# A change to a kernel

A Trainium2 kernel in Tile for eight cores. Each change is traced through the code before it is run; then its result is given, and at the end why.

## The reference

~~~python
import numpy as np
import jax
import jax.numpy as jnp
def _softmax(x, axis=-1):
    return jax.nn.softmax(x, axis=axis)
def _gelu(x):
    return jax.nn.gelu(x, approximate=True)
def _silu(x):
    return jax.nn.silu(x)
def _sigmoid(x):
    return jax.nn.sigmoid(x)
def _layernorm(x, axis=-1, eps=1e-05):
    m = jnp.mean(x, axis=axis, keepdims=True)
    v = jnp.var(x, axis=axis, keepdims=True)
    return (x - m) / jnp.sqrt(v + eps)
def _scatter_add(tgt, idx, src, axis=0):
    return tgt.at[idx].add(src)
def _segment_sum(src, seg, n):
    return jax.ops.segment_sum(src, seg, n)
kernel_name = 'mk_rec_standalone_d1_rec_r8_cb001e'
def setup_float32(seed: int=0):
    np.random.seed(seed)
    _w = jnp.asarray
    def _rec_inputs():
        import jax
        import jax.numpy as jnp
        _rk = jax.random.key(0)
        r_inputs = -0.000849101 + 1.0004 * jax.random.normal(jax.random.fold_in(_rk, 1), (512, 39, 16), jnp.float32)
        return r_inputs
    r_inputs = _rec_inputs()
    def _L0_rec_setup():
        import jax, jax.numpy as jnp
        import numpy as np
        B, F0, D = (256, 39, 16)
        LAYER_SIZES = [128, 128, 128]
        key = jax.random.key(0)
        ks = jax.random.split(key, 1 + 2 * len(LAYER_SIZES))
        inputs = jax.random.normal(ks[0], (B, F0, D), dtype=jnp.float32)
        out = {'inputs': inputs}
        field_nums = [F0]
        for i, size in enumerate(LAYER_SIZES):
            fk = field_nums[-1]
            fan_in = F0 * fk
            scale = np.sqrt(2.0 / (fan_in + size)).astype(np.float32)
            out[f'w{i}'] = jax.random.normal(ks[1 + 2 * i], (F0, fk, size), dtype=jnp.float32) * scale
            out[f'b{i}'] = jnp.zeros((size,), dtype=jnp.float32)
            field_nums.append(size // 2)
        return out
    _L0_rec_all = _L0_rec_setup()
    _L0_rec_in = {k: v for k, v in _L0_rec_all.items() if k in ('w0', 'w1', 'w2', 'b0', 'b1', 'b2')}
    del _L0_rec_all
    return {'r_inputs': r_inputs, 'L0_rec_w0': _L0_rec_in['w0'], 'L0_rec_w1': _L0_rec_in['w1'], 'L0_rec_w2': _L0_rec_in['w2'], 'L0_rec_b0': _L0_rec_in['b0'], 'L0_rec_b1': _L0_rec_in['b1'], 'L0_rec_b2': _L0_rec_in['b2']}
def reference_float32(r_inputs, L0_rec_w0, L0_rec_w1, L0_rec_w2, L0_rec_b0, L0_rec_b1, L0_rec_b2):
    import jax
    import jax.numpy as jnp
    def _L0_rec_ref(inputs, w0, w1, w2, b0, b1, b2):
        import jax, jax.numpy as jnp
        import numpy as np
        B, F0, D = (256, 39, 16)
        LAYER_SIZES = [128, 128, 128]
        x0 = inputs
        xk = inputs
        params = [(w0, b0), (w1, b1), (w2, b2)]
        n_layers = len(params)
        direct = []
        for idx, (W, b) in enumerate(params):
            z = jnp.einsum('bhd,bkd,hks->bsd', x0, xk, W) + b[None, :, None]
            z = jax.nn.relu(z)
            if idx != n_layers - 1:
                half = z.shape[1] // 2
                xk = z[:, :half, :]
                direct.append(z[:, half:, :])
            else:
                direct.append(z)
        logit = jnp.sum(jnp.concatenate(direct, axis=1), axis=-1)
        return logit
    y = _L0_rec_ref(r_inputs, L0_rec_w0, L0_rec_w1, L0_rec_w2, L0_rec_b0, L0_rec_b1, L0_rec_b2)
    return y
_drawn_inputs = setup_float32
def setup_float32(seed=0):
    import zlib
    import numpy as np
    out = dict(_drawn_inputs(seed))
    spreads = {'L0_rec_b0': (0.0, 0.1), 'L0_rec_b1': (0.0, 0.1), 'L0_rec_b2': (0.0, 0.1)}
    factors = {}
    for name, (base, spread) in spreads.items():
        noise = np.random.default_rng([zlib.crc32(name.encode()), seed]).standard_normal(out[name].shape)
        drawn = base * np.exp(spread * noise) if base else spread * noise
        out[name] = jnp.asarray(drawn.astype(out[name].dtype))
    for name, factor in factors.items():
        out[name] = (out[name] * factor).astype(out[name].dtype)
    return out
def setup_inputs():
    return {k: jnp.asarray(v).astype(jnp.bfloat16) for k, v in setup_float32(0).items()}
def reference(**inputs):
    out = reference_float32(**{k: v.astype(jnp.float32) for k, v in inputs.items()})
    return jax.tree.map(lambda v: v.astype(jnp.bfloat16), out)
~~~

## The kernel

This version passes the check below.

~~~python
from contextlib import ExitStack
import concourse.bass as bass
import ml_dtypes
import numpy as np
from concourse import mybir
BF = mybir.dt.bfloat16
F32 = mybir.dt.float32
ALU = mybir.AluOpType
ACTF = mybir.ActivationFunctionType
AX = mybir.AxisListType
EQ = ALU.is_equal
BLOC = 64
NC = 4
NS = 12
NB = BLOC // NC
N = NB * 16
H = BLOC // 2
FIELDS = [list(range(a, a + 15, 2)) for a in (0, 1, 16, 17)] + [list(range(31, 39))]
XA, XB = 0, 2
def pair4(p, g):
    if p < 112:
        return 32 + p // 16, 2 * (p % 16) + g
    e, i = divmod(p - 112, 7)
    return 32 + i, 32 + (i + 2 * e + g) % 7
def input_shard_spec():
    return {"r_inputs": (("core_a", "core_b", "hbm"), None, None)}
def tables():
    tab, tab2 = np.zeros((39, 7, 128), np.float32), np.zeros((49, 5, 128), np.float32)
    for p in range(128):
        kl, h8 = divmod(p, 8)
        for g in range(2):
            tab[2 * kl + g, XA + g, p] = 1
        for t in range(5):
            tab[FIELDS[t][h8], XB + t, p] = t < 4 or h8 > 0
        for g in range(2 * (p < 126)):
            i, j = pair4(p, g)
            tab2[i, 0, p] = tab2[j, 1 + g, p] = 1
            if j >= 32:
                tab2[7 * (i - 32) + j - 32, 3 + g, p] = tab2[7 * (j - 32) + i - 32, 3 + g, p] = 1
    return [t.reshape(len(t), -1).astype(ml_dtypes.bfloat16) for t in (tab, tab2)]
def kernel(tc, ins, outs):
    nc = tc.nc
    x, out = ins["r_inputs"], outs[0]
    w0, w1, w2 = ins["L0_rec_w0"], ins["L0_rec_w1"], ins["L0_rec_w2"]
    bs = [ins["L0_rec_b0"], ins["L0_rec_b1"], ins["L0_rec_b2"]]
    t1, t2 = tables()
    tab_d = nc.inline_tensor(t1)
    tab2_d = nc.inline_tensor(t2)
    with tc.sbuf_pool(name="c", bufs=1) as cp, tc.sbuf_pool(name="zp", bufs=6) as zp, \
            tc.tile_pool(name="dr", bufs=1, space=bass.MemoryType.DRAM) as dr, \
            tc.tile_pool(name="pz", bufs=3, space=bass.MemoryType.PSUM) as pz, \
            tc.tile_pool(name="pb", bufs=4, space=bass.MemoryType.PSUM) as pb, \
            tc.tile_pool(name="ps", bufs=1, space=bass.MemoryType.PSUM) as ps, \
            tc.manual_schedule():
        xA = cp.tile([128, NB, 16], BF, name="xA")
        xB = cp.tile([128, NB, 16], BF, name="xB")
        tab = cp.tile([128, 7 * 128], BF, name="tab")
        tab2 = cp.tile([128, 5 * 128], BF, name="tab2")
        spr = cp.tile([128, 4, 16, 8], BF, name="spr")
        xs = dr.tile([42, H * 16], BF, name="xs")
        w0s = cp.tile([128, 5, 2, 128], BF, name="w0s")
        wT = cp.tile([128, 2, 128], BF, name="wT")
        w4p = [cp.tile([128, 2, 128], BF, name=f"w4p{i}") for i in range(2)]
        w0c = cp.tile([128, 3, 128], BF, name="w0c")
        w4 = cp.tile([128, 2, 128], BF, name="w4")
        bb = cp.tile([128, 3], BF, name="bb")
        bias = cp.tile([128, 3], F32, name="bias")
        wl = [cp.tile([128, 5, 4, 128], BF, name=f"wl{i}") for i in range(2)]
        xb = cp.tile([128, 2, 5, 2 * N], BF, name="xb")
        xa = cp.tile([128, 2, 2, 2 * N], BF, name="xa")
        y4 = cp.tile([128, 2, 2 * N], BF, name="y4")
        a4 = cp.tile([128, 2, 2, 2 * N], BF, name="a4")
        r = [cp.tile([128, BLOC, 16], BF, name=f"r{i}") for i in range(3)]
        xk = [cp.tile([128, 2, 4, 2 * N], BF, name=f"xk{i}") for i in range(2)]
        S = [cp.tile([128, 192], BF, name=f"S{i}") for i in range(3)]
        one = cp.tile([128, 1], BF, name="one")
        ident = cp.tile([128, 128], BF, name="ident")
        idm = cp.tile([128, 16, 8], BF, name="idm")
        mask = cp.tile([128, 1], F32, name="mask")
        pre = cp.tile([1, 1], BF, name="pre")
        idmf = idm[:].rearrange("p k h -> p (k h)")
        def cols(c):
            return slice(c * N, (c + 1) * N)
        def at(tile, s, c):
            return tile[:, c // 2, s, (c % 2) * N:(c % 2 + 1) * N]
        def fields(w, t):
            f = FIELDS[t]
            return w[f[0]:f[-1] + 1:f[1] - f[0]]
        def ldw0(eng, t):
            if t in (1, 3):
                eng.dma_start(out=w0s[:, t, 1], in_=fields(w0, t)[:, 1:32:2, :].rearrange("h k s -> k h s"))
            else:
                eng.dma_start(out=w0s[:, t].rearrange("p g s -> p (g s)"),
                              in_=fields(w0, t)[:, 0:32, :].rearrange("h (k g) s -> k h (g s)", g=2))
        def ldwT(eng, i):
            eng.dma_start(out=wT[:, i], in_=w0[1:32:2, 16 * i:16 * i + 15:2, :])
        def ldw(eng, i, t):
            eng.dma_start(out=wl[i][:, t].rearrange("p g s -> p (g s)"),
                          in_=fields((w1, w2)[i], t).rearrange("h (k g) s -> k h (g s)", g=4))
        lo, hi, both = slice(0, N), slice(N, 2 * N), slice(0, 2 * N)
        def zero_fill(eng, t):
            eng.memset(t.bitcast(F32), 0.0)
        def ldbias(eng, i):
            eng.dma_start(out=bb[:, i:i + 1], in_=bs[i][:].rearrange("(s o) -> s o", o=1))
        nc.vector.memset(one[:], 1.0)
        zero_fill(nc.gpsimd, xA[:].rearrange("p b d -> p (b d)"))
        zero_fill(nc.vector, tab[:])
        zero_fill(nc.vector, xB[:].rearrange("p b d -> p (b d)"))
        zero_fill(nc.vector, tab2[:])
        zero_fill(nc.vector, w0c[:].rearrange("p g s -> p (g s)"))
        nc.sync.dma_start(out=xA[0:39], in_=x[0:NB].rearrange("b h d -> h b d"))
        nc.sync.dma_start(out=tab[0:39], in_=tab_d[:, :])
        nc.sync.dma_start(out=tab2[0:49], in_=tab2_d[:, :])
        nc.sync.dma_start(out=xB[0:39], in_=x[NB:H].rearrange("b h d -> h b d"))
        ldw0(nc.sync, 0)
        ldw0(nc.sync, 2)
        nc.sync.dma_start(out=xs[0:39].rearrange("h (b d) -> h b d", d=16), in_=x[H:].rearrange("b h d -> h b d"))
        ldw0(nc.sync, 1)
        ldw0(nc.sync, 3)
        nc.sync.dma_start(out=xs[39:42].rearrange("h (b d) -> h b d", d=16), in_=x[H:, 32:35].rearrange("b h d -> h b d"))
        nc.gpsimd.dma_start(out=w4p[0][0:112].rearrange("p g s -> p (g s)"), in_=w0[32:39, 0:32, :].rearrange("i (m g) s -> i m (g s)", g=2))
        nc.gpsimd.affine_select(out=ident[:], in_=one[:].to_broadcast([128, 128]), pattern=[[-1, 128]], base=0,
                                channel_multiplier=1, compare_op=EQ, fill=0.0)
        for g in range(2):
            nc.gpsimd.dma_start(out=w4p[1][0:112, g], in_=w0[g:32:2, 32:39, :].rearrange("m i s -> i m s"))
        nc.gpsimd.dma_start(out=w0c[0:49, 1], in_=w0[32:39, 32:39, :])
        ldwT(nc.gpsimd, 0)
        ldwT(nc.gpsimd, 1)
        ldbias(nc.gpsimd, 0)
        for t in range(4):
            ldw(nc.gpsimd, 0, t)
        ldbias(nc.gpsimd, 1)
        ldbias(nc.gpsimd, 2)
        zero_fill(nc.vector, y4[96:128, 1])
        zero_fill(nc.vector, a4[96:128, 1].rearrange("p g n -> p (g n)"))
        for t in S:
            zero_fill(nc.vector, t[:])
        nc.scalar.activation(pre[:], one[0:1, :], ACTF.Relu)
        nc.scalar.copy(spr[:], ident[:].rearrange("p (k g) -> p g k", g=4)[:, :, 0:16].unsqueeze(3).to_broadcast([128, 4, 16, 8]))
        nc.vector.tensor_copy(idm[:, :, 1:8], ident[:].rearrange("p (k h) -> p k h", h=8)[:, :, 1:8])
        nc.vector.memset(idm[:, :, 0], 0.0)
        with nc.allow_low_precision("0/1"):
            nc.vector.tensor_reduce(mask[:], idmf, AX.X, ALU.max)
        def busy(n):
            pw = ps.tile([128, 512], F32, name="s")
            for _ in range(n):
                nc.tensor.matmul(pw[:], one[:].to_broadcast([128, 128]), one[:].to_broadcast([128, 512]), start=True, stop=True)
        busy(6)
        def rep(us, q, dst, copy, tab=tab):
            w = q.stop - q.start
            p = pb.tile([128, 512], F32, name="pb")
            for i, u in enumerate(us):
                nc.tensor.matmul(p[:, i * w:(i + 1) * w], tab[:, u:u + 128],
                                 (xB if q.start else xA)[:].rearrange("p b d -> p (b d)"), start=True, stop=True)
            copy(dst, p[:, 0:len(us) * w] if len(us) == 1 else p[:].rearrange("p (u n) -> p u n", u=len(us)))
        act, dve = nc.scalar.copy, nc.vector.tensor_copy
        def rep_xa(c, copy):
            rep((128 * XA, 128 * (XA + 1)), cols(c), at(xa, slice(0, 2), c), copy)
        def rep_xb(c, t, copy):
            rep((128 * (XB + t), 128 * (XB + t + 2)), cols(c), at(xb, slice(t, t + 3, 2), c), copy)
        def rep_x4(c, copy):
            rep((128 * (XB + 4),), cols(c), at(xb, 4, c), copy)
        def rep_y4(c, copy):
            rep((0,), cols(c), y4[:, c // 2, half(c)], copy, tab2)
        def rep_a4(c, copy):
            rep((128, 256), cols(c), at(a4, slice(0, 2), c), copy, tab2)
        def half(c):
            return slice((c % 2) * N, (c % 2 + 1) * N)
        def mult(eng, dst, a, b):
            eng.tensor_tensor(dst, a, b, op=ALU.mult)
        def prod0(p, q, part, eng):
            n = q.stop - q.start
            b, a = xb[:, p, :, q], xa[:, p, :, q]
            zt = zp.tile([128, 2, 2, n] if part == 0 else [128, 2, n], BF, name=f"z{min(part, 1)}_{n}")
            if part == 0:
                mult(eng, zt[:], b[:, 0:3:2].unsqueeze(2).to_broadcast([128, 2, 2, n]), a.unsqueeze(1).to_broadcast([128, 2, 2, n]))
                return [(w0s[:, 2 * i, g], zt[:, i, g]) for i in range(2) for g in range(2)]
            if part == 1:
                mult(eng, zt[:], b[:, 1:4:2], a[:, 1:2].to_broadcast([128, 2, n]))
                return [(w0s[:, 2 * i + 1, 1], zt[:, i]) for i in range(2)]
            mult(eng, zt[:], y4[:, p, q].unsqueeze(1).to_broadcast([128, 2, n]), a4[:, p, :, q])
            return [(w4[:, g], zt[:, g]) for g in range(2)]
        def prod(li, p, q, g0, ng, eng=None):
            n = q.stop - q.start
            t = slice(0, 4) if eng is None else slice(4, 5)
            nt = t.stop - t.start
            zt = zp.tile([128, ng, nt, n], BF, name=f"zt{ng}_{nt}_{n}")
            mult(eng or nc.vector, zt[:], xb[:, p, t, q].unsqueeze(1).to_broadcast([128, ng, nt, n]),
                 xk[li - 1][:, p, g0:g0 + ng, q].unsqueeze(2).to_broadcast([128, ng, nt, n]))
            return [(wl[li - 1][:, t.start + u, g0 + g], zt[:, g, u]) for g in range(ng) for u in range(nt)]
        def mm(z, pairs, first=False, last=False, q=slice(0, None)):
            for i, (w, m) in enumerate(pairs):
                nc.tensor.matmul(z, w, m[:, q], start=first and i == 0, stop=last and i == len(pairs) - 1)
        def relu(z, li, c, n=1):
            nc.scalar.activation(r[li][:, c * NB:(c + n) * NB].rearrange("p b d -> p (b d)"), z[:], ACTF.Relu, bias=bias[:, li:li + 1])
        def spread(li, c, gs=range(4), eng=nc.sync):
            for g in gs:
                eng.dma_start(out=xk[li][:, c // 2, g, half(c)], in_=r[li][g:64:4, c * NB:(c + 1) * NB].rearrange("p b d -> p (b d)").unsqueeze(1).to_broadcast([16, 8, N]))
        def zero():
            return pz.tile([128, N], F32, name="z")
        def dsum(li, c, b0=0):
            lo = 64 if li < 2 else 0
            q = slice(c * NB + b0, c * NB + NB)
            with nc.allow_low_precision("f32 sum of 16, rounded once to the output type"):
                nc.vector.tensor_reduce(S[li][lo:128, q], r[li][lo:128, q], AX.X, ALU.add)
        def asum(li, b):
            lo = 64 if li < 2 else 0
            with nc.allow_low_precision("f32 sum of 16, rounded once to the output type"):
                nc.scalar.activation(r[li][lo:, b], r[li][lo:, b], ACTF.Relu, accum_out=S[li][lo:, b:b + 1])
        def asums(n):
            for _ in range(n):
                asum(*sums.pop(0))
        def drop_spare(i):
            nc.scalar.activation(wl[i][:, 4], wl[i][:, 4], ACTF.Copy, scale=mask[:])
        sums = [(0, b) for b in range(NB, BLOC)] + [(1, b) for b in range(NB, 2 * NB)]
        def spread_pe(c, i, copy):
            p = pb.tile([128, 512], F32, name="pb")
            for g in range(2):
                nc.tensor.matmul(p[:, g * N:(g + 1) * N], spr[:, 2 * i + g].rearrange("p k h -> p (k h)"),
                                 r[0][:, c * NB:(c + 1) * NB].rearrange("p b d -> p (b d)"), start=True, stop=True)
            if i:
                copy(xk[0][:, c // 2, 2 * i:2 * i + 2, half(c)], p[:].rearrange("p (u n) -> p u n", u=2))
            else:
                for g in range(2):
                    copy(xk[0][:, c // 2, g, half(c)], p[:, g * N:(g + 1) * N])
        rep_xb(0, 0, act)
        rep_xa(0, dve)
        rep_xb(0, 1, act)
        rep_y4(0, act)
        rep_a4(0, act)
        a0, a1, a2 = [prod0(0, lo, k, nc.vector) for k in range(3)]
        nc.vector.tensor_tensor(w0s[:, 0:3:2, 1], w0s[:, 0:3:2, 1], wT[:, 0:2], op=ALU.add)
        nc.vector.tensor_copy(bias[:, 0:1], bb[:, 0:1])
        p4 = pb.tile([128, 512], F32, name="pb")
        for i, (u, w) in enumerate(((ident[0:112], w4p[0][0:112]), (ident[0:112], w4p[1][0:112]), (tab2[:, 384:512], w0c[:, 1:3]), (tab2[:, 512:640], w0c[:, 0:2]))):
            nc.tensor.matmul(p4[:, 0:256], u, w.rearrange("p g s -> p (g s)"), start=i == 0, stop=i == 3)
        act(w4[:].rearrange("p g s -> p (g s)"), p4[:, 0:256])
        rep_xb(1, 0, act)
        z0 = zero()
        mm(z0[:], a0[0::2], first=True)
        rep_xa(1, act)
        rep_x4(0, dve)
        mm(z0[:], a2)
        mm(z0[:], a1)
        mm(z0[:], a0[1::2], last=True)
        relu(z0, 0, 0)
        rep_xb(1, 1, act)
        b0 = prod0(0, hi, 0, nc.vector)
        rep_y4(1, dve)
        b1 = prod0(0, hi, 1, nc.vector)
        z1 = zero()
        spread_pe(0, 0, act)
        rep_a4(1, act)
        mm(z1[:], b0, first=True)
        spread_pe(0, 1, act)
        rep_x4(1, act)
        nc.sync.dma_start(out=xa[:, 1].rearrange("p g n -> p (g n)"), in_=xs[0:32].rearrange("(k g) n -> k (g n)", g=2).unsqueeze(1).to_broadcast([16, 8, 4 * N]))
        for a in range(2):
            nc.sync.dma_start(out=xb[:, 1, 2 * a:2 * a + 2].rearrange("p g n -> p (g n)"), in_=xs[16 * a:16 * a + 16].rearrange("(h q) n -> h (q n)", q=2).unsqueeze(0).to_broadcast([16, 8, 4 * N]))
        v = xs[32:42]
        nc.sync.dma_start(out=y4[0:112, 1], in_=xs[32:39].unsqueeze(1).to_broadcast([7, 16, 2 * N]))
        nc.sync.dma_start(out=a4[0:112, 1].rearrange("p g n -> p (g n)"), in_=xs[0:32].rearrange("(m g) n -> m (g n)", g=2).unsqueeze(0).to_broadcast([7, 16, 4 * N]))
        nc.sync.dma_start(out=y4[112:126, 1], in_=xs[32:39].unsqueeze(0).to_broadcast([2, 7, 2 * N]))
        nc.sync.dma_start(out=a4[112:126, 1].rearrange("p g n -> p (g n)"), in_=bass.AP(v.tensor, v.offset, [[4 * N, 2], [2 * N, 7], [1, 4 * N]]))
        ldw(nc.sync, 0, 4)
        mm(z1[:], b1)
        e = [prod(1, 0, lo, 0, 1)]
        b2 = prod0(0, hi, 2, nc.vector)
        e += [prod(1, 0, lo, g, 1) for g in (1, 2)]
        zA = zero()
        mm(zA[:], e[0][:3], first=True)
        mm(z1[:], b2, last=True)
        mm(zA[:], e[0][3:])
        relu(z1, 0, 1)
        spread(0, 1)
        nc.sync.dma_start(out=xb[:, 1, 4], in_=xs[31:39].unsqueeze(0).to_broadcast([16, 8, 2 * N]))
        mm(zA[:], e[1])
        mm(zA[:], e[2])
        e4 = prod(1, 0, lo, 0, 2, nc.gpsimd) + prod(1, 0, lo, 2, 2, nc.gpsimd)
        asums(10)
        for c, q in ((2, lo), (3, hi)):
            k = [prod0(1, q, 0, nc.vector), prod0(1, q, 1, nc.gpsimd)]
            if c == 2:
                e = prod(1, 0, lo, 3, 1)
            k.append(prod0(1, q, 2, nc.vector))
            if c == 3:
                nc.vector.tensor_copy(bias[:, 1:3], bb[:, 1:3])
                ldw(nc.gpsimd, 1, 2)
                spread(0, 2, [3], nc.gpsimd)
            z = zero()
            for w in k:
                mm(z[:], w, first=w is k[0], last=w is k[2])
            relu(z, 0, c)
            if c == 2:
                mm(zA[:], e)
            spread(0, c, range(3 if c == 2 else 4))
            asums(6 if c == 2 else 3)
        mm(zA[:], e4, last=True)
        relu(zA, 1, 0)
        spread(1, 0, (0, 1))
        ldw(nc.sync, 1, 0)
        spread(1, 0, (2, 3))
        ldw(nc.sync, 1, 1)
        asums(9)
        sizes = (64, 32, 16, 16)
        mine = [cp.tile([k, 128], BF, name=f"mine{i}") for i, k in enumerate(sizes)]
        every = [cp.tile([k, 8, 128], BF, name=f"every{i}") for i, k in enumerate(sizes)]
        orow = out[:, :].rearrange("(r b) s -> b r s", r=8)
        stack = ExitStack()
        re = cp.tile([128, NB, 16], BF, name="re")
        Se = cp.tile([128, 16], BF, name="Se")
        def send(cc, i, tp, b0, n, c0):
            act(mine[i][:], tp[0:n, 0:128])
            sem = cc.sems[i]
            inc = cc.remote_dma_broadcast_einops(every[i][:], mine[i][:], remote_sem=sem, repeat="R p f -> S p R f")
            cc.wait_inc(sem, inc, acquire=[every[i][:]])
            nc.sync.dma_start(out=orow[b0:b0 + n, :, c0:c0 + 128], in_=every[i][:])
        def flip(li, b0, n, tp, c0):
            lo = 64 if li < 2 else 0
            nc.tensor.matmul(tp[:, c0:c0 + 128 - lo], S[li][:, b0:b0 + 128], ident[:, lo:128], start=True, stop=True)
        seq = [(1, 1), (1, 2), (1, 3), (2, 0), (2, 1), (2, 2), (2, 3)]
        dsums = [[], [(1, 0)], [], [(1, 2)], [(1, 3)], [(2, 0), (2, 1)], [(2, 2)]]
        for n, (li, c) in enumerate(seq):
            z = zero()
            late = n == 1
            if n < 6:
                w = []
                for g in (0, 2) if n < 3 else (0,):
                    w += prod(li, c // 2, half(c), g, 2 if n < 3 else 4, nc.gpsimd)
                if n < 2:
                    ldw(nc.gpsimd, 1, 3 + n)
            if n == 3:
                dsum(0, 0)
            e = [prod(li, c // 2, half(c), g, 1 if late else 2) for g in (range(4) if late else (0, 2))]
            for k in dsums[n]:
                dsum(*k)
            if n == 6:
                break
            if n == 3:
                e[0] = [e[0][i] for i in (0, 2, 3, 4, 6, 7, 1, 5)]
            mm(z[:], e[0], first=True)
            if n == 5:
                tp = ps.tile([128, 512], F32, name="s")
                flip(0, 0, 64, tp, 0)
                flip(1, 0, 64, tp, 64)
                cc = stack.enter_context(tc.collective(replica_groups=[list(range(8))], shared_outs=[e[:] for e in every], sems=4))
                send(cc, 0, tp, 0, 64, 0)
                w6 = prod(2, 1, hi, 0, 2, nc.gpsimd)
                mm(z[:], e[1][:6])
                e[1] = e[1][6:]
                tp = ps.tile([128, 512], F32, name="s")
                flip(2, 0, 32, tp, 0)
                send(cc, 1, tp, 0, 32, 128)
                w6 += prod(2, 1, hi, 2, 2, nc.gpsimd)
            for p in e[1:]:
                mm(z[:], p)
            mm(z[:], w, last=True)
            relu(z, li, c)
            if li == 1:
                spread(1, c)
            if n in (0, 2):
                drop_spare(n // 2)
            asums((8, 12, 10, 6, 0, 0, 0)[n])
        def last_sum(z, b):
            nc.vector.tensor_scalar(re[:, b].rearrange("p b d -> p (b d)"), z, bias[:, 2:3], 0.0, op0=ALU.add, op1=ALU.max)
            with nc.allow_low_precision("f32 sum of 16, rounded once to the output type"):
                nc.vector.tensor_reduce(Se[:, b], re[:, b], AX.X, ALU.add)
        for b in (slice(0, NS), slice(NS, NB)):
            q = slice(16 * b.start, 16 * b.stop)
            z = zero()
            mm(z[:, q], e[0], first=True, q=q)
            mm(z[:, q], w6[:2], q=q)
            mm(z[:, q], e[1], q=q)
            if b.start == 0:
                tp = ps.tile([128, 512], F32, name="s")
                flip(2, 32, 16, tp, 0)
                send(cc, 2, tp, 32, 16, 128)
            mm(z[:, q], w6[2:], last=True, q=q)
            last_sum(z[:, q], b)
        tp = ps.tile([128, 512], F32, name="s")
        nc.tensor.matmul(tp[0:16, 0:128], Se[:], ident[:], start=True, stop=True)
        send(cc, 3, tp, 48, 16, 128)
        stack.close()
~~~

## The check

Each version is built for the chip and then run in the instruction-level simulator with its race detector on. The run must end, and the outputs must be finite and agree with the reference within bounds. A version can fail by a data race, a semaphore race, a deadlock, NaN or inf, wrong values, a read of memory that it has not written, or a refusal by the build. The simulator fills memory that was never written with NaN and refuses most reads of bytes that still belong to an earlier tile. Tile gives a tile its slot at its first write; tiles of one tag take their slots in the order in which the code first writes them, while other ready work may be reordered; a deadlock over slots is found when the kernel is built. The race detector takes semaphore waits and drains, with what follows from them, as order. Queue order serves between TensorE's matmuls and transposes, except in the row-tile case below; on another engine it does not order a compute instruction's write after an earlier compute instruction's read, whatever the distance. It also counts as data races, when nothing orders them, two engines on one PSUM bank and 32-partition quadrant, reads included; two matmuls from different row tiles of one tiling mode into one bank and quadrant; and two Pool instructions in which different Q7 cores both read or both write the same 16 partitions, the cores being counted from each operand's start partition. A wait on an engine's compute instruction covers its earlier compute instructions. Most reads of SBUF or PSUM bytes last written under another tensor's name are refused, padding included.

## Change 1, to the kernel above

~~~diff
--- before.py
+++ after.py
@@ -61,6 +61,8 @@
         w0s = cp.tile([128, 5, 2, 128], BF, name="w0s")
         wT = cp.tile([128, 2, 128], BF, name="wT")
         w4p = [cp.tile([128, 2, 128], BF, name=f"w4p{i}") for i in range(2)]
+        wF = cp.tile([128, 2, 128], BF, name="wF")
+        wM = cp.tile([128, 3, 128], BF, name="wM")
         w0c = cp.tile([128, 3, 128], BF, name="w0c")
         w4 = cp.tile([128, 2, 128], BF, name="w4")
         bb = cp.tile([128, 3], BF, name="bb")
@@ -130,11 +132,13 @@
         for t in range(4):
             ldw(nc.gpsimd, 0, t)
         ldbias(nc.gpsimd, 1)
-        ldbias(nc.gpsimd, 2)
+        nc.gpsimd.dma_start(out=wF[0:64, 0], in_=w0[0:16:2, 16:31:2, :])
+        nc.gpsimd.dma_start(out=wF[64:128, 1], in_=w0[17:32:2, 1:16:2, :])
         zero_fill(nc.vector, y4[96:128, 1])
         zero_fill(nc.vector, a4[96:128, 1].rearrange("p g n -> p (g n)"))
         for t in S:
             zero_fill(nc.vector, t[:])
+        zero_fill(nc.vector, wF[:].rearrange("p g s -> p (g s)"))
         nc.scalar.activation(pre[:], one[0:1, :], ACTF.Relu)
         nc.scalar.copy(spr[:], ident[:].rearrange("p (k g) -> p g k", g=4)[:, :, 0:16].unsqueeze(3).to_broadcast([128, 4, 16, 8]))
         nc.vector.tensor_copy(idm[:, :, 1:8], ident[:].rearrange("p (k h) -> p k h", h=8)[:, :, 1:8])
@@ -175,6 +179,16 @@
             if part == 0:
                 mult(eng, zt[:], b[:, 0:3:2].unsqueeze(2).to_broadcast([128, 2, 2, n]), a.unsqueeze(1).to_broadcast([128, 2, 2, n]))
                 return [(w0s[:, 2 * i, g], zt[:, i, g]) for i in range(2) for g in range(2)]
+            if part == 3:
+                mult(eng, zt[:], b[:, 2:3].to_broadcast([128, 2, n]), a)
+                return [(wM[:, 1], zt[:, 0]), (w0s[:, 2, 1], zt[:, 1])]
+            if part == 4:
+                mult(eng, zt[:], b[:, 0:2], a[:, 1:2].to_broadcast([128, 2, n]))
+                return [(w0s[:, 0, 1], zt[:, 0]), (wM[:, 2], zt[:, 1])]
+            if part == 5:
+                for u, t, g in ((slice(0, 64), 0, 0), (slice(64, 128), 3, 1)):
+                    mult(eng, zt[u, 0], b[u, t], a[u, g])
+                return [(wM[:, 0], zt[:, 0])]
             if part == 1:
                 mult(eng, zt[:], b[:, 1:4:2], a[:, 1:2].to_broadcast([128, 2, n]))
                 return [(w0s[:, 2 * i + 1, 1], zt[:, i]) for i in range(2)]
@@ -273,23 +287,31 @@
         mm(zA[:], e[0][3:])
         relu(z1, 0, 1)
         spread(0, 1)
+        pM = pb.tile([128, 512], F32, name="pb")
+        for u, w in ((slice(0, 64), w0s[:, 0, 0]), (slice(64, 128), w0s[:, 3, 1])):
+            nc.tensor.matmul(pM[u, 0:128], ident[:, u], w, start=True, stop=True)
+        for i, w in ((1, w0s[:, 2, 0]), (2, w0s[:, 1, 1])):
+            nc.tensor.matmul(pM[:, i * 128:(i + 1) * 128], ident[:], w, start=True, stop=False)
+            nc.tensor.matmul(pM[:, i * 128:(i + 1) * 128], ident[:], wF[:, i - 1], start=False, stop=True)
+        act(wM[:].rearrange("p g s -> p (g s)"), pM[:, 0:384])
         nc.sync.dma_start(out=xb[:, 1, 4], in_=xs[31:39].unsqueeze(0).to_broadcast([16, 8, 2 * N]))
         mm(zA[:], e[1])
         mm(zA[:], e[2])
         e4 = prod(1, 0, lo, 0, 2, nc.gpsimd) + prod(1, 0, lo, 2, 2, nc.gpsimd)
         asums(10)
         for c, q in ((2, lo), (3, hi)):
-            k = [prod0(1, q, 0, nc.vector), prod0(1, q, 1, nc.gpsimd)]
+            k = [prod0(1, q, 3, nc.vector), prod0(1, q, 4, nc.gpsimd), prod0(1, q, 5, nc.vector)]
             if c == 2:
                 e = prod(1, 0, lo, 3, 1)
             k.append(prod0(1, q, 2, nc.vector))
             if c == 3:
-                nc.vector.tensor_copy(bias[:, 1:3], bb[:, 1:3])
+                nc.vector.tensor_copy(bias[:, 1:2], bb[:, 1:2])
                 ldw(nc.gpsimd, 1, 2)
                 spread(0, 2, [3], nc.gpsimd)
             z = zero()
+            k = [k[i] for i in ((0, 2, 1, 3) if c == 2 else (0, 2, 3, 1))]
             for w in k:
-                mm(z[:], w, first=w is k[0], last=w is k[2])
+                mm(z[:], w, first=w is k[0], last=w is k[3])
             relu(z, 0, c)
             if c == 2:
                 mm(zA[:], e)
@@ -301,6 +323,7 @@
         ldw(nc.sync, 1, 0)
         spread(1, 0, (2, 3))
         ldw(nc.sync, 1, 1)
+        ldbias(nc.sync, 2)
         asums(9)
         sizes = (64, 32, 16, 16)
         mine = [cp.tile([k, 128], BF, name=f"mine{i}") for i, k in enumerate(sizes)]
@@ -331,6 +354,7 @@
                     ldw(nc.gpsimd, 1, 3 + n)
             if n == 3:
                 dsum(0, 0)
+                nc.vector.tensor_copy(bias[:, 2:3], bb[:, 2:3])
             e = [prod(li, c // 2, half(c), g, 1 if late else 2) for g in (range(4) if late else (0, 2))]
             for k in dsums[n]:
                 dsum(*k)
~~~

### Trace

1. The hunks, in order.
 - New tiles `wF` [128,2,128] BF (512 B per partition) and `wM` [128,3,128] BF (768 B).
 - `ldbias(nc.gpsimd, 2)` leaves the Pool queue. Two DMAs, into `wF[0:64, 0]` and `wF[64:128, 1]`, take its place.
 - A Vector `zero_fill` of all of `wF` is added after the loop over `S`.
 - `prod0` gains parts 3, 4 and 5, under tag `z1_256`.
 - `pM` (tag `pb`) is filled by six matmuls and copied to `wM` by ScalarE.
 - For c = 2 and 3, `k` holds parts 3, 4, 5, 2, reordered; `last` is `k[3]`.
 - The bias copy `1:3` becomes `1:2`. `ldbias(nc.sync, 2)` follows `ldw(nc.sync, 1, 1)`, and column 2 is copied at n == 3.

2. Space. The growth is 1280 B per partition. The largest tag, `zt2_4_256`, takes 6 × 4096 B, and the listed tiles come to roughly 110 KiB, far below the limit. No new PSUM tag appears: 3 + 4 + 1 = 8 banks as before.

3. What algebra is intended? `xa[g]` on partition p = 8·kl + h8 holds field 2kl+g, and `xb[t]` holds `FIELDS[t][h8]`. The block t=0, g=0 with k = 16..30 even multiplies the same pairs of x as t=2, g=0 with k = 0..14 even. So the new code drops the first half-block and adds its weight to the second.
 - For partitions 0..63 the addend must be `w0[k, h]`, k = 0..14, h = 16..30. That is exactly `w0[0:16:2, 16:31:2, :]`, 8 × 8 rows of 128, going to `wF[0:64, 0]`.
 - The odd case mirrors it: t=1, k = 17..31, partitions 64..127, from `w0[17:32:2, 1:16:2, :]`.
 The slices and partition halves agree.

4. Which pairs remain in the products? Part 3 gives t=2 with g=0 (`wM[:, 1]`) and g=1 (`w0s[:, 2, 1]`). Part 4 gives t=0, g=1 (`w0s[:, 0, 1]`) and t=1, g=1 (`wM[:, 2]`). Part 5 gives t=0, g=0 on partitions 0..63 and t=3, g=1 on 64..127, with `wM[:, 0]`. The dropped pieces, t=0, g=0 on 64..127 and t=3, g=1 on 0..63, are the ones whose weights must arrive through `wF`. Every other pair is present once.

5. Who writes `wF` last before it is read? In code order the writers are `nc.gpsimd.dma_start(out=wF[0:64, 0], ...)`, then `nc.gpsimd.dma_start(out=wF[64:128, 1], ...)`, then, after the fills of `y4`, `a4` and the three `S` tiles, `zero_fill(nc.vector, wF[:].rearrange("p g s -> p (g s)"))`. The fill covers 128 partitions × 256 bf16, both loaded halves included. It overlaps the DMAs' bytes, so Tile gives it a write-after-write dependency on them and it runs once they have landed. Contrast `w0c`: its fill stands before `nc.gpsimd.dma_start(out=w0c[0:49, 1], ...)`. After the fill no line writes `wF` again; the only later mentions are the reads `wF[:, i - 1]`. At that read `wF` is therefore all zeros.

6. Could the order come out the other way and save the data? Dependencies follow the traced order of accesses to a tile, and a DMA reordered behind the fill would break that tracked dependency. Both are accesses to one tile, so there is no unordered pair to call a race. The memory is written, so no NaN comes from it.

7. The `pM` matmuls. The first two write partitions 0..63 and 64..127, columns 0..127, each with `start=True`; these are different column tiles, legal within one bank, and both contract over all 128 rows. Group i=1 opens and closes on columns 128..255 before i=2 opens with `start=True`. That start clears the bank's bits, but per the Trainium skill's PSUM page it clears bits and not data, and no earlier group adds again. Within each group `start=False` adds `ident.T @ wF`, which is zero. So `wM[:, 1]` is just `w0s[:, 2, 0]` and `wM[:, 2]` just `w0s[:, 1, 1]`. The copy reads columns 0..383, all written.

8. Part 5 operands: `zt[u, 0]`, `b[u, t]`, `a[u, g]` all start at partition 0 or all at 64, so Vector's two SBUF inputs share a quadrant. `zt[:, 1]` stays unwritten, but only `zt[:, 0]` is returned. No unwritten read follows.

9. Slots of `z1_256`: a1, a2, b1, b2 take 1..4; c=2 takes 5..8 and c=3 takes 9..12, with six buffers. The seventh needs one of the first six released, as a1 is by `mm(z[:], a1)`, issued earlier; the twelfth needs six of the eleven before it released, and a1, a2, b1, b2 and the c=2 tiles are read by matmuls that stand in the code before c=3 starts. No cycle forms. For `pb`, the `act` into `wM` releases `pM`.

10. Accumulation flags: for order (0,2,1,3) `k[0]` is part 3 and `k[3]` part 2; for (0,2,3,1) `k[3]` is part 4. Each list's first matmul starts the bank and its last one stops it. The Pool multiply of part 4 touches SBUF only.

11. Bias: column 2 of `bb` is loaded on the SP queue before the n loop; `nc.vector.tensor_copy(bias[:, 2:3], bb[:, 2:3])` at n == 3 precedes `relu(z, 2, 0)` of that same trip and `last_sum`. Column 1 is copied at c == 3, before `relu(zA, 1, 0)`. Both reads are covered.

12. How large is the error from step 5? For c=2 and c=3, batches 32..63 of every core, layer 0 loses 64 even and 64 odd (h,k) weights out of 39 × 39 = 1521. With weights of equal scale that is about 8% of z's variance, near 29% of its standard deviation, and it feeds layers 1 and 2. Batches 0..31 use parts 0..2 and stay right.

13. Weighing. The only fault found is certain on every schedule: the fill erases both `wF` loads, so the folded weights vanish for half the batch. The run should finish with finite outputs that differ well beyond rounding, so the forecast is wrong values. The other new accesses, the riskiest being the shared bank of `pM`, are closed in step 7.

Verdict before the run: it gives wrong values (chance of passing: 3 in 100).

### Result

The version gave wrong values.

~~~text
AssertionError: relative error 8.560720e-02 > 2e-2
assert 0.0856071951343623 < 0.02
~~~

## Trying a fix

Step 5 found it: the late `zero_fill` of `wF` erases both loads, and the weights folded by step 3 vanish. The message's relative error 8.560720e-02, over the bound 2e-2, is the loss that step 12 describes. The fill has to precede both loads, beside the one of `w0c`.

~~~diff
--- before.py
+++ after.py
@@ -111,4 +111,5 @@
         zero_fill(nc.vector, tab2[:])
         zero_fill(nc.vector, w0c[:].rearrange("p g s -> p (g s)"))
+        zero_fill(nc.vector, wF[:].rearrange("p g s -> p (g s)"))
         nc.sync.dma_start(out=xA[0:39], in_=x[0:NB].rearrange("b h d -> h b d"))
         nc.sync.dma_start(out=tab[0:39], in_=tab_d[:, :])
@@ -139,5 +140,4 @@
         for t in S:
             zero_fill(nc.vector, t[:])
-        zero_fill(nc.vector, wF[:].rearrange("p g s -> p (g s)"))
         nc.scalar.activation(pre[:], one[0:1, :], ACTF.Relu)
         nc.scalar.copy(spr[:], ident[:].rearrange("p (k g) -> p g k", g=4)[:, :, 0:16].unsqueeze(3).to_broadcast([128, 4, 16, 8]))
~~~

With the fill first, each load waits for it and then replaces its 64 partitions of one slot. The other halves stay zero, so the matmuls over all 128 rows add only the intended weights. The fill is moved, so tiles and space are unchanged. The Pool queue's two loads now wait for an early Vector fill that needs nothing from Pool, so no cycle arises. A second value error hidden by the first is the remaining risk; slices, halves and pairings all match on recount. Chance of passing: 94 in 100.

The patched version passed the check.

The run confirms that moving the fill is enough in the check; the patched version was not run on a chip. The patch cures the fault: the same fill and loads now run in the useful order, and the whole folding stays. It gives up nothing of the change beyond the loads having to wait for the early fill. The two hunks are one move, and the code shows no other fill behind its loads.

## Why change 1 failed

The deciding rule comes from Tile's tracking: overlapping writes to one tile keep the order in which the code writes them, so the last writer that stands before a read in the code decides the bytes it finds. Before the change every fill, those of `w0c` and of `y4[96:128, 1]` included, stood ahead of the loads into its tile. A chip would be harmed too, since the same ordered instructions erase the weights there.

The trace in hindsight. Step 5 decided it, and step 6 rightly excluded a race and an unwritten read. The result settles that the erased weights push the output's error past the bound, which step 12 estimated only inside layer 0 and did not carry to the output. Step 9's quoted `mm(z[:], a1)` stands in the code as `mm(z0[:], a1)`; its slot counts hold. One figure is false: step 2's "roughly 110 KiB". The tiles of `cp` come to about 75 KiB per partition and the six tags of `zp`, with six buffers each, to 72 KiB, so the sum is about 147 KiB. That is still below the limit, and the verdict does not rest on it. The pass of the patched version bears out that nothing else in the change was wrong for the check.

To carry over. When several writes to one tile overlap before a read, such as a zero fill of the whole tile and DMAs into parts of it, check that the write whose bytes the read needs stands last of them in the code, because Tile keeps overlapping writes in the order of the code.
